# A change to a kernel

A Trainium2 kernel in raw Bass. Each change is traced through the code before it is run; then its result is given, and at the end why.

## The inputs

From the reference program:

~~~python
kernel_name = 'mk_seq_preln_d1_jaxref_r8_2ebc8a'
_drawn_inputs = setup_inputs
def setup_inputs(seed: int=0):
    np.random.seed(seed)
    _w = jnp.asarray
    def _L0_attn_setup():
        import jax, jax.numpy as jnp
        import numpy as np
        HIDDEN = 256
        N_HEADS = 16
        HEAD_DIM = HIDDEN // N_HEADS
        def rotate_half(x):
            x1, x2 = jnp.split(x, 2, axis=-1)
            return jnp.concatenate([-x2, x1], axis=-1)
        key = jax.random.key(seed)
        k0, k1, k2, k3, k4 = jax.random.split(key, 5)
        B, S = (1, 256)
        scale = 1.0 / np.sqrt(HIDDEN)
        return {'hidden_states': jax.random.normal(k0, (B, S, HIDDEN), dtype=jnp.float32), 'Wq': jax.random.normal(k1, (HIDDEN, HIDDEN), dtype=jnp.float32) * scale, 'Wk': jax.random.normal(k2, (HIDDEN, HIDDEN), dtype=jnp.float32) * scale, 'Wv': jax.random.normal(k3, (HIDDEN, HIDDEN), dtype=jnp.float32) * scale, 'Wo': jax.random.normal(k4, (HIDDEN, HIDDEN), dtype=jnp.float32) * scale, 'gate': jnp.zeros((1, N_HEADS, 1, 1), dtype=jnp.float32)}
    _L0_attn_in = _L0_attn_setup()
    def _L0_ffn_setup():
        import jax, jax.numpy as jnp
        import numpy as np
        B, S, D, H = (4, 256, 256, 1024)
        def fwht(x):
            orig_shape = x.shape
            n = orig_shape[-1]
            x = x.reshape(-1, n)
            h = 1
            while h < n:
                xb = x.reshape(-1, n // (2 * h), 2, h)
                a = xb[:, :, 0, :]
                b = xb[:, :, 1, :]
                x = jnp.stack([a + b, a - b], axis=2).reshape(-1, n)
                h *= 2
            scale = jnp.asarray(1.0 / np.sqrt(n), dtype=x.dtype)
            return (x * scale).reshape(orig_shape)
        key = jax.random.key(seed)
        kx, k1, k2, k3 = jax.random.split(key, 4)
        x = jax.random.normal(kx, (B, S, D), dtype=jnp.float32)
        W1 = jax.random.normal(k1, (H, D), dtype=jnp.float32) * (1.0 / np.sqrt(D))
        W2 = jax.random.normal(k2, (D, H), dtype=jnp.float32) * (1.0 / np.sqrt(H))
        W3 = jax.random.normal(k3, (H, D), dtype=jnp.float32) * (1.0 / np.sqrt(D))
        return {'x': x, 'W1': W1, 'W2': W2, 'W3': W3}
    _L0_ffn_in = _L0_ffn_setup()
    _d = {'L0_attn_hidden_states': _L0_attn_in['hidden_states'], 'L0_attn_Wq': _L0_attn_in['Wq'], 'L0_attn_Wk': _L0_attn_in['Wk'], 'L0_attn_Wv': _L0_attn_in['Wv'], 'L0_attn_Wo': _L0_attn_in['Wo'], 'L0_attn_gate': _L0_attn_in['gate'], 'L0_ffn_W1': _L0_ffn_in['W1'], 'L0_ffn_W2': _L0_ffn_in['W2'], 'L0_ffn_W3': _L0_ffn_in['W3']}
    _x0 = _d['L0_attn_hidden_states']
    _d['L0_attn_hidden_states'] = jax.random.normal(jax.random.fold_in(jax.random.key(seed), 1), (4, 256, 256), dtype=_x0.dtype)
    del _x0
    return _d
def setup_inputs(seed=0):
    import zlib
    import numpy as np
    out = dict(_drawn_inputs(seed))
    spreads = {'L0_attn_gate': (0.0, 2.0)}
    factors = {}
    for name, (base, spread) in spreads.items():
        noise = np.random.default_rng([zlib.crc32(name.encode()), seed]).standard_normal(out[name].shape)
        drawn = base * np.exp(spread * noise) if base else spread * noise
        out[name] = jnp.asarray(drawn.astype(out[name].dtype))
    for name, factor in factors.items():
        out[name] = (out[name] * factor).astype(out[name].dtype)
    return out
~~~

## The kernel

This version passes the check below. Parts that the changes do not touch are left out, as marked.

~~~python
from contextlib import ExitStack
import numpy as np
import concourse.bass as bass
from concourse import mybir
F32 = mybir.dt.float32
F32R = mybir.dt.float32r
ALU = mybir.AluOpType
ACT = mybir.ActivationFunctionType
AX = mybir.AxisListType
P = 128
NB, S, D = 4, 256, 256
NH, HD = 16, 16
FF = 1024
TT = S // P
DC = D // P
FC = FF // P
NG = NH // 4
HH = NH // DC
STRIP = 32
VW = HD + 1
MAXROW = 64
EPS = 1e-5
SCALE = HD ** -0.5
C_ID, C_HAD, C_COS, C_SIN, C_MASK = 0, P, 2 * P, 2 * P + S, 2 * P + 2 * S
NCONST = C_MASK + HH
# ... lines 26 to 40 left out
def build(nc, x, wqT, wkT, wvT, woT, gate, w1T, w3T, w2T, const, out):
    with ExitStack() as ctx:
        def sb(name, shape, dt=F32):
            return ctx.enter_context(nc.sbuf_tensor(name, shape, dt))
        def sem(name):
            return ctx.enter_context(nc.semaphore(name))
        def bank(name):
            return ctx.enter_context(nc.psum_tensor(name, [P, 2, 256], F32))
        score_bank = [bank("score_bank0"), bank("score_bank1")]
        exp_bank = [bank("exp_bank0"), bank("exp_bank1")]
        pv_bank = bank("pv_bank")
        misc_bank = [bank("misc_bank0"), bank("misc_bank1")]
        down_bank = bank("down_bank")
        xs = sb("xs", [P, NB, TT, D])
        cst = sb("cst", [P, NCONST])
        ident = cst[:, C_ID:C_ID + P]
# ... lines 57 to 63 left out
        w2_raw = narrow_raw[:, :].rearrange("p (c n) -> p c n", c=FC)
        w2_b = wide_raw[:, 1, :, :].rearrange("p c (k n) -> p (c k) n", n=D)
# ... lines 66 to 70 left out
        w13_hi = sb("w13_hi", [P, 2, DC, FF], F32R)
        w13_lo = sb("w13_lo", [P, 2, DC, FF], F32R)
        w2_hi = sb("w2_hi", [P, FC, D], F32R)
        w2_lo = sb("w2_lo", [P, FC, D], F32R)
        wo = sb("wo", [P, NG, D])
        stats = sb("stats", [P, TT, 6])
        mv = sb("mv", [P, TT, 2])
        var_eps = sb("var_eps", [P, TT])
        rstd = sb("rstd", [P, TT])
        mhalf = sb("mhalf", [P, TT])
        xn = sb("xn", [P, TT, D])
        hT_hi = sb("hT_hi", [P, DC, S], F32R)
        hT_lo = sb("hT_lo", [P, DC, S], F32R)
        h2T_hi = sb("h2T_hi", [P, DC, S], F32R)
        h2T_lo = sb("h2T_lo", [P, DC, S], F32R)
# ... lines 86 to 108 left out
        hid_hi = sb("hid_hi", [P, 3, S], F32R)
        hid_lo = sb("hid_lo", [P, 3, S], F32R)
        parts = nc.dram_tensor("parts", [NB, 2, DC, 2, P, S], F32, kind="Internal").ap()
# ... lines 112 to 118 left out
        (ln_stats, ln_mv, ln_ve, ln_rstd, ln_xn, hT_ps, hT_hi_s, hT_lo_s, h2T_ps, h2T_hi_s, h2T_lo_s) = [
            sem(n) for n in ("ln_stats ln_mv ln_ve ln_rstd ln_xn hT_ps hT_hi_s hT_lo_s h2T_ps h2T_hi_s h2T_lo_s").split()]
# ... lines 121 to 130 left out
        (up_ps, tanh_s, gated_s, hid_s, hid_hi_s, hid_lo_s, down_ps, y_s, y_out) = [sem(n) for n in (
            "up_ps tanh_s gated_s hid_s hid_hi_s hid_lo_s down_ps y_s y_out").split()]
        block = ctx.enter_context(nc.Block())
        ROUNDS = range(-1, NB + 1)
        def chunk(b, c):
            return FC * b + c if 0 <= b < NB else None
        def chunk_bank(n):
            return (exp_bank if n % FC in (7, 0, 1, 2) else score_bank)[n % 2]
        def has(b):
            return 0 <= b < NB
        PIECES = (slice(0, 2), slice(2, 3), slice(3, 4))
        NP = len(PIECES)
        LN_ORDER = []
        LN_ORDER.append((1, 0))
        for r in ROUNDS:
            if has(r - 1):
                LN_ORDER.append((2, r - 1))
            if has(r + 2):
                LN_ORDER.append((1, r + 2))
        LN = {key: n for n, key in enumerate(LN_ORDER)}
        def xn_read(n):
            which, b = LN_ORDER[n]
            return (hT_ps if which == 1 else h2T_ps), b + 1
        @block.sync
        def _(sp):
            def xv(ap, b):
                return ap[b].rearrange("(t p) d -> p t d", p=P)
            sp.dma_start(xs[:, 0], xv(x, 0)).then_inc(x_in[0], 16)
            for m, w in enumerate((wqT, wkT)):
                sp.dma_start(wqkv_raw[:, m], w.rearrange("(c p) n -> p c n", p=P)).then_inc(wqkv_in[m], 16)
            sp.dma_start(xs[:, 1], xv(x, 1)).then_inc(x_in[1], 16)
            for m, w in enumerate((w1T, w3T)):
                sp.dma_start(wide_raw[:, m], w.rearrange("(c p) n -> p c n", p=P)).then_inc(w13_in[m], 16)
            sp.wait_ge(wqkv_hi_s, 3)
            sp.wait_ge(wqkv_lo_s, 3)
            sp.dma_start(w2_raw, w2T.rearrange("(c p) n -> p c n", p=P)).then_inc(w2_in, 16)
            for b in range(2, NB):
                sp.dma_start(xs[:, b], xv(x, b)).then_inc(x_in[b], 16)
            sp.wait_ge(wo_zero, 1)
            for j in range(4):
                sp.dma_start(wo[STRIP * j:STRIP * j + HD, :, :],
                             woT.rearrange("(g j e) n -> j e g n", j=4, e=HD)[j]).then_inc(wo_in, 16)
            def write_parts(b, c):
                for half, (t, ready) in enumerate(((part_hi, part_hi_s), (part_lo, part_lo_s))):
                    sp.wait_ge(ready, DC * b + c + 1)
                    sp.dma_start(parts[b, half, c].rearrange("m p n -> p m n"), t[:, c].bitcast(F32)).then_inc(parts_out[c], 16)
            def load_stacks(b, c):
                sp.wait_ge(parts_out[c], 32 * (b + 1))
                if b == 0:
                    sp.wait_ge(stack_zero, 2)
                else:
                    sp.wait_ge(exp_ps, NH * (b - 1) + HH * (c + 1))
                for m, stack, slots in ((0, q_stack, (0, 1, 0)), (1, k_stack, (0, 0, 1))):
                    for s, half in enumerate(slots):
                        sp.dma_start(stack[HD * s:HD * s + HD, HH * c:HH * c + HH, :].bitcast(F32),
                                     parts[b, half, c, m].rearrange("(h d) n -> d h n", d=HD)).then_inc(stack_in[c], 16)
            def load_max(b):
                sp.wait_ge(nm_lo_s, b + 1)
                sp.dma_start(q_stack[MAXROW + 1:MAXROW + 2, :, :].rearrange("o h (t n) -> o (h t) n", t=TT).bitcast(F32),
                             nmT_lo[:].bitcast(F32)).then_inc(maxrow_in, 16)
            def store(b):
                sp.wait_ge(y_s, b + 1)
                sp.dma_start(xv(out, b), xs[:, b]).then_inc(y_out, 16)
            for r in ROUNDS:
                if has(r + 1):
                    for c in range(DC):
                        write_parts(r + 1, c)
                if has(r):
                    load_max(r)
                if has(r + 1):
                    for c in range(DC):
                        load_stacks(r + 1, c)
                if has(r - 2):
                    store(r - 2)
            store(NB - 1)
            sp.wait_ge(y_out, 16 * NB)
            for c in range(DC):
                sp.wait_ge(parts_out[c], 32 * NB)
        @block.scalar
        def _(act):
# ... lines 211 to 215 left out
            for m in range(3):
                act.wait_ge(wqkv_in[m], 16)
                act.activation(wqkv_hi[:, m], wqkv_raw[:, m], ACT.Copy).then_inc(wqkv_hi_s, 1)
            def evac_hT(b):
                act.wait_ge(hT_ps, b + 1)
                if b >= 1:
                    act.wait_ge(v_ps, b)
                act.activation(hT_hi[:], misc_bank[0][:], ACT.Copy).then_inc(hT_hi_s, 1)
            def split_parts(b, c):
                act.wait_ge(rope_sum, DC * b + c + 1)
                if b >= 1:
                    act.wait_ge(parts_out[c], 32 * b)
                act.activation(part_hi[:, c], roped[:, c], ACT.Copy).then_inc(part_hi_s, 1)
            def evac_v(b):
                act.wait_ge(v_ps, b + 1)
                if b < 2:
                    act.wait_ge(v_const, 4)
                else:
                    act.wait_ge(pv_group, NG * (b - 1))
                act.activation(v_strips[b % 2][:, :, :, 0:HD],
                               misc_bank[0][:].rearrange("p t (h e) -> p t h e", e=HD), ACT.Copy).then_inc(v_sb, 1)
            def exp_elu(b):
                act.wait_ge(neg_s, b + 1)
                act.activation(elu, elu, ACT.Exp).then_inc(elu_s, 1)
            def evac_kfT(b):
                act.wait_ge(kfT_ps, b + 1)
                if b >= 1:
                    act.wait_ge(mem_ps, b)
                act.activation(kfT[:], misc_bank[0][:], ACT.Copy).then_inc(kfT_sb, 1)
            def evac_lin(b, u):
                act.wait_ge(lin_ps, 2 * b + u + 1)
                if b == 0:
                    act.wait_ge(w1_lo_s, 1)
                else:
                    act.wait_ge(comb_s, NP * b)
                act.activation(lin[:, 2 * u:2 * u + 2, :], misc_bank[u][:], ACT.Copy).then_inc(lin_sb, 1)
            def split_max(b):
                act.wait_ge(maxT_ps, b + 1)
                if b >= 1:
                    act.wait_ge(maxrow_in, 32 * b)
                act.activation(nmT_hi[:], pv_bank[0:TT * NH, 0, 0:P], ACT.Copy, scale=-1.0).then_inc(nm_hi_s, 1)
                act.wait_ge(nm_hi_s, b + 1)
                act.dma_start(q_stack[MAXROW:MAXROW + 1, :, :].rearrange("o h (t n) -> o (h t) n", t=TT).bitcast(F32),
                              nmT_hi[:].bitcast(F32)).then_inc(maxrow_in, 16)
            def exp_head(b, h):
                act.wait_ge(exp_ps, NH * b + h + 1)
                if NH * b + h >= 8:
                    act.wait_ge(pv_group, (NH * b + h - 8) // 4 + 1)
                act.activation(prob[:, h % 8], exp_bank[h % 2][:], ACT.Exp, scale=SCALE).then_inc(prob_s, 1)
            def evac_att(b, u):
                gs = PIECES[u]
                act.wait_ge(pv_group, NG * b + gs.stop)
                if b >= 1:
                    act.wait_ge(wo_ps, b)
                src = (pv_bank[:], pv_bank[:, 0:1], misc_bank[1][:, 0:1])[u]
                act.activation(att[:, gs, :], src, ACT.Copy).then_inc(att_sb, 1)
            def evac_h2T(b):
                act.wait_ge(h2T_ps, b + 1)
                if b >= 1:
                    act.wait_ge(up_ps, FC * b)
                act.activation(h2T_hi[:], pv_bank[:], ACT.Copy).then_inc(h2T_hi_s, 1)
            def ffn_tanh(n):
                act.wait_ge(up_ps, n + 1)
                if n == 0:
                    act.wait_ge(w1_lo_s, 1)
                if n >= 3:
                    act.wait_ge(hid_hi_s, n - 2)
                    act.wait_ge(hid_lo_s, n - 2)
                act.activation(ffn_work[n % 3], chunk_bank(n)[:, 0, :], ACT.Tanh, scale=0.5).then_inc(tanh_s, 1)
            def split_hid(n):
                act.wait_ge(hid_s, n + 1)
                if n >= 3:
                    act.wait_ge(down_ps, n - 2)
                act.activation(hid_hi[:, n % 3, :], ffn_work[n % 3], ACT.Copy).then_inc(hid_hi_s, 1)
            def ffn_step(n):
                if n is not None:
                    ffn_tanh(n)
                    if n % FC >= 1:
                        split_hid(n - 1)
            def split_wide(m):
                act.wait_ge(w13_in[m], 16)
                act.activation(w13_hi[:, m], wide_raw[:, m], ACT.Copy).then_inc(w13_hi_s, 1)
            def evac_hadamard(u):
                act.wait_ge(had_ps, u + 1)
                act.activation(w2_raw[:, 2 * u:2 * u + 2, :], exp_bank[u % 2][:], ACT.Copy, scale=1.0 / 64).then_inc(had_sb, 1)
            def split_w2():
                act.wait_ge(fly, 6)
                act.activation(w2_hi[:], w2_b, ACT.Copy).then_inc(w2_hi_s, 1)
            evac_hT(0)
            for m in range(2):
                split_wide(m)
            for r in ROUNDS:
                if has(r + 1):
                    split_parts(r + 1, 0)
                if has(r - 2):
                    ffn_tanh(chunk(r - 2, 7))
                if has(r + 1):
                    split_parts(r + 1, 1)
                if has(r - 2):
                    split_hid(chunk(r - 2, 7))
                if has(r - 1):
                    evac_h2T(r - 1)
# ... lines 318 to 362 left out
        def _(pool):
            pool.memset(mhalf[:], -0.5).then_inc(mhalf_set, 1)
            pool.memset(q_stack[:].bitcast(F32), 0.0).then_inc(stack_zero, 1)
            def ln_power(n):
                if n == 0:
                    pool.wait_ge(mhalf_set, 1)
                pool.wait_ge(ln_ve, n + 1)
                if n >= 1:
                    pool.wait_ge(ln_xn, TT * n)
                pool.tensor_tensor(rstd[:], var_eps[:], mhalf[:], ALU.pow).then_inc(ln_rstd, 1)
            def rope_sums(b, c):
                pool.wait_ge(feat_s, b)
                pool.wait_ge(part_hi_s, DC * b)
                pool.wait_ge(part_lo_s, DC * b)
                pool.wait_ge(rope_prod, 4 * b + 2 * c + 2)
                pool.tensor_tensor(roped[:, c], prod[:, 2 * c], prod[:, 2 * c + 1],
                                   (ALU.subtract, ALU.add)[c]).then_inc(rope_sum, 1)
            def low_parts(b):
                for c in range(DC):
                    pool.wait_ge(part_hi_s, DC * b + c + 1)
                    pool.wait_ge(parts_out[c], 32 * b)
                    pool.tensor_tensor(part_lo[:, c], roped[:, c], part_hi[:, c].bitcast(F32), ALU.subtract).then_inc(part_lo_s, 1)
            def negative_part(b):
                pool.wait_ge(rope_sum, DC * (b + 1))
                pool.tensor_scalar(elu, roped[:], 0.0, None, ALU.min).then_inc(neg_s, 1)
            def hid_low(n):
                if n is None:
                    return
                pool.wait_ge(hid_hi_s, n + 1)
                if n >= 3:
                    pool.wait_ge(down_ps, n - 2)
                pool.tensor_tensor(hid_lo[:, n % 3, :], ffn_work[n % 3], hid_hi[:, n % 3, :].bitcast(F32),
                                   ALU.subtract).then_inc(hid_lo_s, 1)
            def norm_linear(b):
                pool.wait_ge(rden_s, (NP + 1) * b + 1)
                v = lin.rearrange("p g n -> p (g n)")
                pool.tensor_tensor(v, v, rden, ALU.mult).then_inc(norm_lin, 1)
# ... lines 400 to 406 left out
            pool.wait_ge(w13_hi_s, 2)
            pool.tensor_tensor(w13_lo[:, 1], wide_raw[:, 1], w13_hi[:, 1].bitcast(F32), ALU.subtract).then_inc(w3_lo_s, 1)
            for r in range(0, NB + 1):
                if has(r + 1):
                    rope_sums(r + 1, 0)
                if has(r - 1):
                    ln_power(LN[(2, r - 1)])
                if has(r + 1):
                    rope_sums(r + 1, 1)
                hid_low(chunk(r - 2, 7))
                if has(r + 1):
                    low_parts(r + 1)
                    negative_part(r + 1)
                hid_low(chunk(r - 1, 0))
                hid_low(chunk(r - 1, 1))
                for c in range(2, FC if r == NB else FC - 1):
                    hid_low(chunk(r - 1, c))
                    if c == 3 and has(r + 2):
                        ln_power(LN[(1, r + 2)])
                    if c == 4 and has(r):
                        norm_linear(r)
                if r == 0:
                    pool.wait_ge(w2_hi_s, 1)
                    pool.tensor_tensor(w2_lo[:], w2_b, w2_hi[:].bitcast(F32), ALU.subtract).then_inc(w2_lo_s, 1)
        @block.vector
        def _(dve):
            def zeros_and_ones():
                for k in range(2):
                    dve.memset(v_strips[k][:], 0.0).then_inc(v_const, 1)
                dve.memset(mem[:], 0.0).then_inc(mem_zero, 1)
                dve.wait_ge(v_const, 2)
                for k in range(2):
                    dve.memset(v_strips[k][:, :, :, HD:VW], 1.0).then_inc(v_const, 1)
            def ln_statistics(n):
                which, b = LN_ORDER[n]
                if which == 1:
                    dve.wait_ge(x_in[b], 16)
                else:
                    dve.wait_ge(x2_s, b + 1)
                if n >= 1:
                    dve.wait_ge(ln_mv, TT * n)
                for tt in range(TT):
                    dve.bn_stats(stats[:, tt, :], xs[:, b, tt, :]).then_inc(ln_stats, 1)
                if n >= 1:
                    dve.wait_ge(ln_xn, TT * n)
                for tt in range(TT):
                    dve.wait_ge(ln_stats, TT * n + tt + 1)
                    dve.bn_aggr(mv[:, tt, :], stats[:, tt, :]).then_inc(ln_mv, 1)
                dve.wait_ge(ln_mv, TT * (n + 1))
                if n >= 1:
                    dve.wait_ge(ln_rstd, n)
                dve.tensor_scalar(var_eps[:], mv[:, :, 1], EPS, None, ALU.add).then_inc(ln_ve, 1)
            def ln_normalise(n):
                which, b = LN_ORDER[n]
                dve.wait_ge(ln_rstd, n + 1)
                if n >= 1:
                    dve.wait_ge(*xn_read(n - 1))
                for tt in range(TT):
                    dve.tensor_scalar(xn[:, tt, :], xs[:, b, tt, :], mv[:, tt, 0:1], rstd[:, tt:tt + 1],
                                      ALU.subtract, ALU.mult).then_inc(ln_xn, 1)
            def low_hT(b):
                dve.wait_ge(hT_hi_s, b + 1)
                dve.tensor_tensor(hT_lo[:], misc_bank[0][:], hT_hi[:].bitcast(F32), ALU.subtract).then_inc(hT_lo_s, 1)
            def low_h2T(b):
                dve.wait_ge(h2T_hi_s, b + 1)
                dve.tensor_tensor(h2T_lo[:], pv_bank[:], h2T_hi[:].bitcast(F32), ALU.subtract).then_inc(h2T_lo_s, 1)
            def row_maxima(b, heads):
                for h in heads:
                    n = NH * b + h
                    dve.wait_ge(score_ps, n + 1)
                    if h == 0 and b >= 1:
                        dve.wait_ge(maxT_ps, b)
                    dve.tensor_reduce(rowmax[:, h, :], score_bank[h % 2][:], AX.X, ALU.max).then_inc(rowmax_s, 1)
            def rope_product(b, k):
                if b == 0:
                    dve.wait_ge(const_in, 16)
                else:
                    dve.wait_ge(rope_sum, 2 * b)
                    dve.wait_ge(feat_s, b)
                dve.wait_ge(qk_ps, 2 * (b + 1))
                c, table = ((0, cos2), (1, sin2), (1, cos2), (0, sin2))[k]
                dve.tensor_tensor(prod[:, k], misc_bank[c][:], table, ALU.mult).then_inc(rope_prod, 1)
            def first_rope_sum(c):
                dve.wait_ge(rope_prod, 2 * c + 2)
                dve.tensor_tensor(roped[:, c], prod[:, 2 * c], prod[:, 2 * c + 1],
                                  (ALU.subtract, ALU.add)[c]).then_inc(rope_sum, 1)
            def first_low_parts():
                for c in range(DC):
                    dve.wait_ge(part_hi_s, c + 1)
                    dve.tensor_tensor(part_lo[:, c], roped[:, c], part_hi[:, c].bitcast(F32), ALU.subtract).then_inc(part_lo_s, 1)
            def first_negative_part():
                dve.wait_ge(rope_sum, DC)
                dve.tensor_scalar(elu, roped[:], 0.0, None, ALU.min).then_inc(neg_s, 1)
            def features(b):
                dve.wait_ge(elu_s, b + 1)
                if b >= 1:
                    dve.wait_ge(lin_ps, 2 * b)
                dve.scalar_tensor_tensor(out=feat[:].rearrange("p c m n -> p (c m n)"),
                                         in0=roped[:].rearrange("p c m n -> p (c m n)"), scalar=1.0,
                                         in1=elu.rearrange("p c m n -> p (c m n)"),
                                         op0=ALU.add, op1=ALU.max).then_inc(feat_s, 1)
            def memory_strips(b):
                dve.wait_ge(mem_ps, b + 1)
                if b == 0:
                    dve.wait_ge(mem_zero, 1)
                else:
                    dve.wait_ge(lin_ps, 2 * b)
                for c in range(DC):
                    dve.tensor_tensor(mem[:, c, :, 0:VW],
                                      misc_bank[0][:, c, 0:HH * VW].rearrange("p (h e) -> p h e", e=VW),
                                      mask, ALU.mult).then_inc(mem_sb, 1)
            def weights(b, use):
                n = (NP + 1) * b + use
                groups = slice(0, NG) if use == 0 else PIECES[use - 1]
                cols = slice(groups.start * S, groups.stop * S)
                blocks = den_cols[:, cols].rearrange("p (k n) -> p k n", n=STRIP)
                if use == 0:
                    dve.wait_ge(lin_sb, 2 * (b + 1))
                    src = lin
                    if b == 0:
                        dve.wait_ge(gate_s, 3)
                        dve.wait_ge(fly, 6)
                        dve.wait_ge(had_ps, 4)
                    else:
                        dve.wait_ge(ginv_s, n)
                        dve.wait_ge(norm_att, NP * b)
                else:
                    dve.wait_ge(att_sb, NP * b + use)
                    src = att[:, groups, :]
                    dve.wait_ge(inv_s, n)
                dve.transpose(den_cols[:, cols], src.rearrange("p g n -> p (g n)")).then_inc(dencol_s, 1)
                dve.wait_ge(dencol_s, n + 1)
                if n >= 1:
                    dve.wait_ge(ginv_s, n)
                dve.reciprocal(inv[:, groups].rearrange("p g k -> p (g k)"), blocks[:, :, HD]).then_inc(inv_s, 1)
                dve.wait_ge(inv_s, n + 1)
                if n >= 1:
                    dve.wait_ge(rden_s, n)
                gw = gate2[:, 1 if use == 0 else 0, groups]
                width = [P, groups.stop - groups.start, S // STRIP]
                dve.tensor_tensor(ginv[:, groups], inv[:, groups], gw.unsqueeze(2).broadcast_to(width), ALU.mult).then_inc(ginv_s, 1)
                dve.wait_ge(ginv_s, n + 1)
                if use > 0:
                    dve.wait_ge(norm_lin, b + 1)
                full = [P, width[1] * width[2], STRIP]
                dve.transpose(rden[:, cols].rearrange("p (k n) -> p k n", n=STRIP),
                              ginv[:, groups].rearrange("p g k -> p (g k)").unsqueeze(2).broadcast_to(full)).then_inc(rden_s, 1)
            def combine(b, u):
                weights(b, u + 1)
                dve.wait_ge(rden_s, (NP + 1) * b + u + 2)
                gs = PIECES[u]
                piece = att[:, gs, :].rearrange("p g n -> p (g n)")
                dve.tensor_tensor(piece, piece, rden[:, gs.start * S:gs.stop * S], ALU.mult).then_inc(norm_att, 1)
                dve.wait_ge(norm_att, NP * b + u + 1)
                dve.wait_ge(norm_lin, b + 1)
                dve.tensor_tensor(piece, piece, lin[:, gs, :].rearrange("p g n -> p (g n)"), ALU.add).then_inc(comb_s, 1)
            def first_residual(b):
                dve.wait_ge(wo_ps, b + 1)
                dve.tensor_tensor(xs[:, b], xs[:, b], pv_bank[:], ALU.add).then_inc(x2_s, 1)
            def low_max(b):
                dve.wait_ge(nm_hi_s, b + 1)
                if b >= 1:
                    dve.wait_ge(maxrow_in, 32 * b)
                dve.scalar_tensor_tensor(out=nmT_lo[:], in0=pv_bank[0:TT * NH, 0, 0:P], scalar=-1.0,
                                         in1=nmT_hi[:].bitcast(F32), op0=ALU.mult, op1=ALU.subtract).then_inc(nm_lo_s, 1)
            def ffn_gate(n):
                if n is None:
                    return
                work = ffn_work[n % 3]
                dve.wait_ge(tanh_s, n + 1)
                dve.scalar_tensor_tensor(out=work, in0=work, scalar=1.0, in1=chunk_bank(n)[:, 0, :],
                                         op0=ALU.add, op1=ALU.mult).then_inc(gated_s, 1)
                dve.wait_ge(gated_s, n + 1)
                dve.tensor_tensor(work, work, chunk_bank(n)[:, 1, :], ALU.mult).then_inc(hid_s, 1)
            def second_residual(b):
                dve.wait_ge(down_ps, FC * (b + 1))
                dve.wait_ge(ln_xn, TT * (LN[(2, b)] + 1))
                dve.tensor_tensor(xs[:, b], xs[:, b], down_bank[:], ALU.add).then_inc(y_s, 1)
            def gate_weights():
                dve.wait_ge(gate_exp, 1)
                dve.tensor_scalar(gsum[:], gexp[:], 1.0, None, ALU.add).then_inc(gate_s, 1)
                dve.wait_ge(gate_s, 1)
                dve.reciprocal(gate2[:, 1], gsum[:]).then_inc(gate_s, 1)
                dve.wait_ge(gate_s, 2)
                dve.tensor_scalar(gate2[:, 0], gate2[:, 1], -1.0, 1.0, ALU.mult, ALU.add).then_inc(gate_s, 1)
            def butterfly(s):
                if s == 0:
                    dve.wait_ge(had_sb, 4)
                    dve.wait_ge(w3_lo_s, 1)
                else:
                    dve.wait_ge(fly, 2 * s)
                src, dst = ((w2_raw, w2_b), (w2_b, w2_raw), (w2_raw, w2_b))[s]
                i, o = (v.rearrange("p (o k i) n -> p o k (i n)", k=2, i=4 >> s) for v in (src, dst))
                for k, op in enumerate((ALU.add, ALU.subtract)):
                    dve.tensor_tensor(o[:, :, k], i[:, :, 0], i[:, :, 1], op).then_inc(fly, 1)
            zeros_and_ones()
            ln_statistics(0)
            ln_normalise(0)
            for m in range(3):
                dve.wait_ge(wqkv_hi_s, m + 1)
                dve.tensor_tensor(wqkv_lo[:, m], wqkv_raw[:, m], wqkv_hi[:, m].bitcast(F32), ALU.subtract).then_inc(wqkv_lo_s, 1)
                if m == 0:
                    low_hT(0)
            ln_statistics(1)
# ... lines 611 to 613 left out
                first_rope_sum(c)
            first_low_parts()
            ln_normalise(1)
            first_negative_part()
            low_hT(1)
            dve.wait_ge(w13_hi_s, 1)
            dve.tensor_tensor(w13_lo[:, 0], wide_raw[:, 0], w13_hi[:, 0].bitcast(F32), ALU.subtract).then_inc(w1_lo_s, 1)
            gate_weights()
            features(0)
            butterfly(0)
            memory_strips(0)
            row_maxima(0, (0, 1))
            for r in range(0, NB + 1):
                for h in range(NH):
                    if has(r) and h >= 2:
                        row_maxima(r, (h,))
                    if h == 1 and has(r - 1):
                        combine(r - 1, 2)
                    if 3 <= h < 7 and has(r + 1):
                        rope_product(r + 1, h - 3)
                    if h == 4 and has(r - 1):
                        first_residual(r - 1)
                        ln_statistics(LN[(2, r - 1)])
                    if h == 7:
                        ffn_gate(chunk(r - 2, 7))
                    if h == 5 and has(r - 1):
                        ln_normalise(LN[(2, r - 1)])
                    if h == 9 and has(r - 1):
                        low_h2T(r - 1)
                    if h == 12:
                        ffn_gate(chunk(r - 1, 0))
                if has(r):
                    low_max(r)
                ffn_gate(chunk(r - 1, 1))
                ffn_gate(chunk(r - 1, 2))
                if has(r - 2):
                    second_residual(r - 2)
                if has(r + 2):
                    ln_statistics(LN[(1, r + 2)])
                ffn_gate(chunk(r - 1, 3))
                if r == 0:
                    butterfly(1)
                if has(r + 2):
                    ln_normalise(LN[(1, r + 2)])
                if r == 0:
                    butterfly(2)
                ffn_gate(chunk(r - 1, 4))
                if has(r):
                    weights(r, 0)
                if has(r + 1):
                    features(r + 1)
                ffn_gate(chunk(r - 1, 5))
                if has(r + 2):
                    low_hT(r + 2)
                if has(r):
                    combine(r, 0)
                ffn_gate(chunk(r - 1, 6))
                if has(r + 1):
                    row_maxima(r + 1, (0,))
                if has(r):
                    combine(r, 1)
# ... lines 675 to 680 left out
        def _(pe):
            free = {}
            def claim(bank):
                if bank.name in free:
                    pe.wait_ge(*free[bank.name])
                return bank
            def three(out_ap, lhs, rhs, start, stop, **kw):
                pe.matmul(out_ap, lhs[0], rhs[0], start=start, stop=False, **kw)
                pe.matmul(out_ap, lhs[0], rhs[1], start=False, stop=False, **kw)
                return pe.matmul(out_ap, lhs[1], rhs[0], start=False, stop=stop, **kw)
            def transpose_rows(n):
                which, b = LN_ORDER[n]
                done, reader = ((hT_ps, hT_lo_s), (h2T_ps, h2T_lo_s))[which - 1]
                if n == 0:
                    pe.wait_ge(const_in, 16)
                pe.wait_ge(ln_xn, TT * (n + 1))
                bank = claim(misc_bank[0] if which == 1 else pv_bank)
                for c in range(DC):
                    for tt in range(TT):
                        mm = pe.transpose(bank[:, c, tt * P:tt * P + P], xn[:, tt, c * P:c * P + P], ident)
                mm.then_inc(done, 1)
                free[bank.name] = (reader, b + 1)
            def project_qk(b, part):
                if part == 0:
                    pe.wait_ge(hT_hi_s, b + 1)
                    pe.wait_ge(hT_lo_s, b + 1)
                if part < 2 and b == 0:
                    pe.wait_ge(wqkv_hi_s, part + 1)
                    pe.wait_ge(wqkv_lo_s, part + 1)
                c, m = divmod(part, 2)
                bank = claim(misc_bank[c]) if m == 0 else misc_bank[c]
                cols = slice(c * P, c * P + P)
                for k in range(DC):
                    mm = three(bank[:, m, :], (wqkv_hi[:, m, k, cols], wqkv_lo[:, m, k, cols]),
                               (hT_hi[:, k, :], hT_lo[:, k, :]), k == 0, k == DC - 1)
                if m == 1:
                    mm.then_inc(qk_ps, 1)
                free[bank.name] = (rope_prod, 4 * (b + 1))
            def project_v(b, tt):
                if b == 0:
                    pe.wait_ge(wqkv_hi_s, 3)
                    pe.wait_ge(wqkv_lo_s, 3)
                bank = claim(misc_bank[0]) if tt == 0 else misc_bank[0]
                rows = slice(tt * P, tt * P + P)
                for k in range(DC):
                    mm = three(bank[:, tt, :], (hT_hi[:, k, rows], hT_lo[:, k, rows]),
                               (wqkv_hi[:, 2, k, :], wqkv_lo[:, 2, k, :]), k == 0, k == DC - 1)
                if tt == TT - 1:
                    mm.then_inc(v_ps, 1)
                free[bank.name] = (v_sb, b + 1)
            def scores(b, heads):
                for h in heads:
                    if h % HH == 0:
                        pe.wait_ge(stack_in[h // HH], 96 * (b + 1))
                    bank = claim(score_bank[h % 2])
                    for tt in range(TT):
                        mm = pe.matmul(bank[:, tt, :], q_stack[0:MAXROW, h, tt * P:tt * P + P], k_stack[0:MAXROW, h, :],
                                       start=True, stop=True)
                    mm.then_inc(score_ps, 1)
                    free[bank.name] = (rowmax_s, NH * b + h + 1)
            def transpose_max(b):
                pe.wait_ge(rowmax_s, NH * (b + 1))
                bank = claim(pv_bank)
                pe.transpose(bank[0:TT * NH, 0, 0:P], rowmax[:].rearrange("p h t -> p (h t)"), ident).then_inc(maxT_ps, 1)
                free[bank.name] = (nm_lo_s, b + 1)
            def shifted_scores(b, h):
                if h == 0:
                    pe.wait_ge(maxrow_in, 32 * (b + 1))
                bank = claim(exp_bank[h % 2])
                for tt in range(TT):
                    mm = pe.matmul(bank[:, tt, :], k_stack[:, h, tt * P:tt * P + P], q_stack[:, h, :],
                                   start=True, stop=True)
                mm.then_inc(exp_ps, 1)
                free[bank.name] = (prob_s, NH * b + h + 1)
            def product_v(b, g, tt):
# ... lines 756 to 766 left out
                if tt == TT - 1:
                    mm.then_inc(pv_group, 1)
                free[bank.name] = (att_sb, NP * b + (1, 1, 2, 3)[g])
            def transpose_features(b):
                pe.wait_ge(feat_s, b + 1)
                bank = claim(misc_bank[0])
                for tt in range(TT):
                    for c in range(DC):
                        mm = pe.transpose(bank[:, tt, c * P:c * P + P], feat[:, c, 1, tt * P:tt * P + P], ident)
                mm.then_inc(kfT_ps, 1)
                free[bank.name] = (kfT_sb, b + 1)
            def memory(b):
                pe.wait_ge(kfT_sb, b + 1)
                pe.wait_ge(v_sb, b + 1)
                bank = claim(misc_bank[0])
                for c in range(DC):
                    for tt in range(TT):
                        mm = pe.matmul(bank[:, c, 0:HH * VW], kfT[:, tt, c * P:c * P + P],
                                       v_strips[b % 2][:, tt, HH * c:HH * c + HH, 0:VW],
                                       start=(tt == 0), stop=(tt == TT - 1))
                mm.then_inc(mem_ps, 1)
                free[bank.name] = (mem_sb, 2 * (b + 1))
            def read_memory(b, c):
                pe.wait_ge(mem_sb, 2 * (b + 1))
                bank = claim(misc_bank[c])
                for u in range(2):
                    mm = pe.matmul(bank[:, u, :], mem[:, c, 4 * u:4 * u + 4, :].rearrange("p h e -> p (h e)"),
                                   feat[:, c, 0, :], start=True, stop=True)
                mm.then_inc(lin_ps, 1)
                free[bank.name] = (lin_sb, 2 * b + c + 1)
            def project_out(b, g):
                if g == 0 and b == 0:
                    pe.wait_ge(wo_in, 64)
                pe.wait_ge(comb_s, NP * b + (1, 1, 2, 3)[g])
                bank = claim(pv_bank) if g == 0 else pv_bank
                for tt in range(TT):
                    mm = pe.matmul(bank[:, tt, :], att[:, g, tt * P:tt * P + P], wo[:, g, :],
                                   start=(g == 0 and tt == 0), stop=(g == NG - 1), skip_group_check=True)
                if g == NG - 1:
                    mm.then_inc(wo_ps, 1)
                free[bank.name] = (x2_s, b + 1)
            def ffn_up(n, m):
                if n is None:
                    return
                b, c = divmod(n, FC)
                if m == 0 and c == 0:
                    if b == 0:
                        pe.wait_ge(w13_hi_s, 2)
                        pe.wait_ge(w1_lo_s, 1)
                        pe.wait_ge(w3_lo_s, 1)
                    pe.wait_ge(h2T_hi_s, b + 1)
                    pe.wait_ge(h2T_lo_s, b + 1)
                bank = claim(chunk_bank(n)) if m == 0 else chunk_bank(n)
                cols = slice(c * P, c * P + P)
                for k in range(DC):
                    mm = three(bank[:, m, :], (w13_hi[:, m, k, cols], w13_lo[:, m, k, cols]),
                               (h2T_hi[:, k, :], h2T_lo[:, k, :]), k == 0, k == DC - 1)
                if m == 1:
                    mm.then_inc(up_ps, 1)
                free[bank.name] = (hid_s, n + 1)
            def ffn_down(n):
                if n is None:
                    return
                b, c = divmod(n, FC)
                if n == 0:
                    pe.wait_ge(w2_hi_s, 1)
                    pe.wait_ge(w2_lo_s, 1)
                pe.wait_ge(hid_hi_s, n + 1)
                pe.wait_ge(hid_lo_s, n + 1)
                bank = claim(down_bank) if c == 0 else down_bank
                for tt in range(TT):
                    rows = slice(tt * P, tt * P + P)
                    mm = three(bank[:, tt, :], (hid_hi[:, n % 3, rows], hid_lo[:, n % 3, rows]),
                               (w2_hi[:, c, :], w2_lo[:, c, :]), c == 0 and tt == 0, c == FC - 1,
                               skip_group_check=True)
                mm.then_inc(down_ps, 1)
                free[bank.name] = (y_s, b + 1)
            def hadamard(u):
                if u == 0:
                    pe.wait_ge(w2_in, 16)
                bank = claim(exp_bank[u % 2])
                for k in range(2):
                    mm = pe.matmul(bank[:, k, :], had, w2_raw[:, 2 * u + k, :], start=True, stop=True)
                mm.then_inc(had_ps, 1)
                free[bank.name] = (had_sb, u + 1)
            UP_AT = ((),) * 10 + ((0,), (1,), (2,), (3,), (4,), (5,))
            UP_IN_EXP = {0: (4, 0), 1: (4, 1), 3: (5, 0), 4: (5, 1), 8: (6, 0), 11: (6, 1)}
            DOWN_IN_EXP = {2: 2, 7: 3, 12: 4}
            transpose_rows(0)
            for part in range(4):
                project_qk(0, part)
            for tt in range(TT):
                project_v(0, tt)
            transpose_rows(1)
            for u in range(4):
                hadamard(u)
            transpose_features(0)
            memory(0)
            scores(0, (0, 1))
            for r in range(0, NB + 1):
                for h in range(NH):
                    if has(r) and h >= 2:
                        scores(r, (h,))
                    if h < 4 and has(r + 1):
                        project_qk(r + 1, h)
                    if 1 <= h < 5 and has(r - 1):
                        project_out(r - 1, h - 1)
                    if h in (9, 10) and has(r + 1):
                        project_v(r + 1, h - 9)
                    if h == 8 and has(r - 1):
                        transpose_rows(LN[(2, r - 1)])
                    if h in (5, 6):
                        ffn_up(chunk(r - 2, 7), h - 5)
                    if h == 11:
                        ffn_down(chunk(r - 2, 7))
# ... lines 882 to 918 left out
def kernel(L0_attn_hidden_states, L0_attn_Wq, L0_attn_Wk, L0_attn_Wv, L0_attn_Wo, L0_attn_gate,
# ... lines 920 to 922 left out
    def turned(w):
        return np.ascontiguousarray(np.asarray(w).T)
# ... lines 925 to 933 left out
    aps = [nc.dram_tensor(f"in_{n}", a.shape, F32, kind="ExternalInput").ap() for n, a in arrays.items()]
    out = nc.dram_tensor("out_y", (NB, S, D), F32, kind="ExternalOutput").ap()
# ... lines 936 to 939 left out
~~~

## The check

Each version is built for the chip and then run in the instruction-level simulator with its race detector on. The run must end, and the outputs must be finite and agree with the reference within bounds. A version can fail by a data race, a semaphore race, a deadlock, NaN or inf, wrong values, a read of memory that it has not written, or a refusal by the build. The simulator fills memory that was never written with NaN and refuses most reads of bytes that still belong to an earlier tile.

## Change 1, to the kernel above

~~~diff
--- before.py
+++ after.py
@@ -151,6 +151,16 @@
         def xn_read(n):
             which, b = LN_ORDER[n]
             return (hT_ps if which == 1 else h2T_ps), b + 1
+        def butterfly(engine, s):
+            if s == 0:
+                engine.wait_ge(had_sb, 4)
+                engine.wait_ge(w3_lo_s, 1)
+            else:
+                engine.wait_ge(fly, 2 * s)
+            src, dst = ((w2_raw, w2_b), (w2_b, w2_raw), (w2_raw, w2_b))[s]
+            i, o = (v.rearrange("p (o k i) n -> p o k (i n)", k=2, i=4 >> s) for v in (src, dst))
+            for k, op in enumerate((ALU.add, ALU.subtract)):
+                engine.tensor_tensor(o[:, :, k], i[:, :, 0], i[:, :, 1], op).then_inc(fly, 1)
         @block.sync
         def _(sp):
             def xv(ap, b):
@@ -269,6 +279,9 @@
                     act.wait_ge(wo_ps, b)
                 src = (pv_bank[:], pv_bank[:, 0:1], misc_bank[1][:, 0:1])[u]
                 act.activation(att[:, gs, :], src, ACT.Copy).then_inc(att_sb, 1)
+            def evac_x2(b):
+                act.wait_ge(ln_stats, TT * (LN[(2, b)] + 1))
+                act.activation(xs[:, b], pv_bank[:], ACT.Copy).then_inc(x2_s, 1)
             def evac_h2T(b):
                 act.wait_ge(h2T_ps, b + 1)
                 if b >= 1:
@@ -305,6 +318,8 @@
             for m in range(2):
                 split_wide(m)
             for r in ROUNDS:
+                if has(r - 1):
+                    evac_x2(r - 1)
                 if has(r + 1):
                     split_parts(r + 1, 0)
                 if has(r - 2):
@@ -416,6 +431,9 @@
                 hid_low(chunk(r - 2, 7))
                 if has(r + 1):
                     low_parts(r + 1)
+                if r == 0:
+                    butterfly(pool, 0)
+                if has(r + 1):
                     negative_part(r + 1)
                 hid_low(chunk(r - 1, 0))
                 hid_low(chunk(r - 1, 1))
@@ -442,11 +460,12 @@
                 if which == 1:
                     dve.wait_ge(x_in[b], 16)
                 else:
-                    dve.wait_ge(x2_s, b + 1)
+                    dve.wait_ge(wo_ps, b + 1)
+                src = xs[:, b] if which == 1 else pv_bank
                 if n >= 1:
                     dve.wait_ge(ln_mv, TT * n)
                 for tt in range(TT):
-                    dve.bn_stats(stats[:, tt, :], xs[:, b, tt, :]).then_inc(ln_stats, 1)
+                    dve.bn_stats(stats[:, tt, :], src[:, tt, :]).then_inc(ln_stats, 1)
                 if n >= 1:
                     dve.wait_ge(ln_xn, TT * n)
                 for tt in range(TT):
@@ -458,6 +477,8 @@
                 dve.tensor_scalar(var_eps[:], mv[:, :, 1], EPS, None, ALU.add).then_inc(ln_ve, 1)
             def ln_normalise(n):
                 which, b = LN_ORDER[n]
+                if which == 2:
+                    dve.wait_ge(x2_s, b + 1)
                 dve.wait_ge(ln_rstd, n + 1)
                 if n >= 1:
                     dve.wait_ge(*xn_read(n - 1))
@@ -560,9 +581,6 @@
                 dve.wait_ge(norm_att, NP * b + u + 1)
                 dve.wait_ge(norm_lin, b + 1)
                 dve.tensor_tensor(piece, piece, lin[:, gs, :].rearrange("p g n -> p (g n)"), ALU.add).then_inc(comb_s, 1)
-            def first_residual(b):
-                dve.wait_ge(wo_ps, b + 1)
-                dve.tensor_tensor(xs[:, b], xs[:, b], pv_bank[:], ALU.add).then_inc(x2_s, 1)
             def low_max(b):
                 dve.wait_ge(nm_hi_s, b + 1)
                 if b >= 1:
@@ -580,7 +598,7 @@
                 dve.tensor_tensor(work, work, chunk_bank(n)[:, 1, :], ALU.mult).then_inc(hid_s, 1)
             def second_residual(b):
                 dve.wait_ge(down_ps, FC * (b + 1))
-                dve.wait_ge(ln_xn, TT * (LN[(2, b)] + 1))
+                dve.wait_ge(x2_s, b + 1)
                 dve.tensor_tensor(xs[:, b], xs[:, b], down_bank[:], ALU.add).then_inc(y_s, 1)
             def gate_weights():
                 dve.wait_ge(gate_exp, 1)
@@ -589,16 +607,6 @@
                 dve.reciprocal(gate2[:, 1], gsum[:]).then_inc(gate_s, 1)
                 dve.wait_ge(gate_s, 2)
                 dve.tensor_scalar(gate2[:, 0], gate2[:, 1], -1.0, 1.0, ALU.mult, ALU.add).then_inc(gate_s, 1)
-            def butterfly(s):
-                if s == 0:
-                    dve.wait_ge(had_sb, 4)
-                    dve.wait_ge(w3_lo_s, 1)
-                else:
-                    dve.wait_ge(fly, 2 * s)
-                src, dst = ((w2_raw, w2_b), (w2_b, w2_raw), (w2_raw, w2_b))[s]
-                i, o = (v.rearrange("p (o k i) n -> p o k (i n)", k=2, i=4 >> s) for v in (src, dst))
-                for k, op in enumerate((ALU.add, ALU.subtract)):
-                    dve.tensor_tensor(o[:, :, k], i[:, :, 0], i[:, :, 1], op).then_inc(fly, 1)
             zeros_and_ones()
             ln_statistics(0)
             ln_normalise(0)
@@ -620,9 +628,8 @@
             dve.tensor_tensor(w13_lo[:, 0], wide_raw[:, 0], w13_hi[:, 0].bitcast(F32), ALU.subtract).then_inc(w1_lo_s, 1)
             gate_weights()
             features(0)
-            butterfly(0)
+            row_maxima(0, (0, 1))
             memory_strips(0)
-            row_maxima(0, (0, 1))
             for r in range(0, NB + 1):
                 for h in range(NH):
                     if has(r) and h >= 2:
@@ -632,7 +639,6 @@
                     if 3 <= h < 7 and has(r + 1):
                         rope_product(r + 1, h - 3)
                     if h == 4 and has(r - 1):
-                        first_residual(r - 1)
                         ln_statistics(LN[(2, r - 1)])
                     if h == 7:
                         ffn_gate(chunk(r - 2, 7))
@@ -652,11 +658,11 @@
                     ln_statistics(LN[(1, r + 2)])
                 ffn_gate(chunk(r - 1, 3))
                 if r == 0:
-                    butterfly(1)
+                    butterfly(dve, 1)
                 if has(r + 2):
                     ln_normalise(LN[(1, r + 2)])
                 if r == 0:
-                    butterfly(2)
+                    butterfly(dve, 2)
                 ffn_gate(chunk(r - 1, 4))
                 if has(r):
                     weights(r, 0)
@@ -794,14 +800,18 @@
                                    feat[:, c, 0, :], start=True, stop=True)
                 mm.then_inc(lin_ps, 1)
                 free[bank.name] = (lin_sb, 2 * b + c + 1)
+            def residual_in(b):
+                bank = claim(pv_bank)
+                for tt in range(TT):
+                    pe.matmul(bank[:, tt, :], ident, xs[:, b, tt, :], start=(tt == 0), stop=False, skip_group_check=True)
             def project_out(b, g):
                 if g == 0 and b == 0:
                     pe.wait_ge(wo_in, 64)
                 pe.wait_ge(comb_s, NP * b + (1, 1, 2, 3)[g])
-                bank = claim(pv_bank) if g == 0 else pv_bank
+                bank = pv_bank
                 for tt in range(TT):
                     mm = pe.matmul(bank[:, tt, :], att[:, g, tt * P:tt * P + P], wo[:, g, :],
-                                   start=(g == 0 and tt == 0), stop=(g == NG - 1), skip_group_check=True)
+                                   start=False, stop=(g == NG - 1), skip_group_check=True)
                 if g == NG - 1:
                     mm.then_inc(wo_ps, 1)
                 free[bank.name] = (x2_s, b + 1)
@@ -815,12 +825,15 @@
                         pe.wait_ge(w1_lo_s, 1)
                         pe.wait_ge(w3_lo_s, 1)
                     pe.wait_ge(h2T_hi_s, b + 1)
-                    pe.wait_ge(h2T_lo_s, b + 1)
                 bank = claim(chunk_bank(n)) if m == 0 else chunk_bank(n)
                 cols = slice(c * P, c * P + P)
                 for k in range(DC):
-                    mm = three(bank[:, m, :], (w13_hi[:, m, k, cols], w13_lo[:, m, k, cols]),
-                               (h2T_hi[:, k, :], h2T_lo[:, k, :]), k == 0, k == DC - 1)
+                    for w in (w13_hi, w13_lo):
+                        pe.matmul(bank[:, m, :], w[:, m, k, cols], h2T_hi[:, k, :], start=(k == 0 and w is w13_hi), stop=False)
+                if m == 0 and c == 0:
+                    pe.wait_ge(h2T_lo_s, b + 1)
+                for k in range(DC):
+                    mm = pe.matmul(bank[:, m, :], w13_hi[:, m, k, cols], h2T_lo[:, k, :], start=False, stop=(k == DC - 1))
                 if m == 1:
                     mm.then_inc(up_ps, 1)
                 free[bank.name] = (hid_s, n + 1)
@@ -832,13 +845,15 @@
                     pe.wait_ge(w2_hi_s, 1)
                     pe.wait_ge(w2_lo_s, 1)
                 pe.wait_ge(hid_hi_s, n + 1)
-                pe.wait_ge(hid_lo_s, n + 1)
                 bank = claim(down_bank) if c == 0 else down_bank
                 for tt in range(TT):
-                    rows = slice(tt * P, tt * P + P)
-                    mm = three(bank[:, tt, :], (hid_hi[:, n % 3, rows], hid_lo[:, n % 3, rows]),
-                               (w2_hi[:, c, :], w2_lo[:, c, :]), c == 0 and tt == 0, c == FC - 1,
-                               skip_group_check=True)
+                    for w in (w2_hi, w2_lo):
+                        pe.matmul(bank[:, tt, :], hid_hi[:, n % 3, tt * P:tt * P + P], w[:, c, :],
+                                  start=(c == 0 and tt == 0 and w is w2_hi), stop=False, skip_group_check=True)
+                pe.wait_ge(hid_lo_s, n + 1)
+                for tt in range(TT):
+                    mm = pe.matmul(bank[:, tt, :], hid_lo[:, n % 3, tt * P:tt * P + P], w2_hi[:, c, :],
+                                   start=False, stop=(c == FC - 1), skip_group_check=True)
                 mm.then_inc(down_ps, 1)
                 free[bank.name] = (y_s, b + 1)
             def hadamard(u):
@@ -861,14 +876,16 @@
             for u in range(4):
                 hadamard(u)
             transpose_features(0)
+            scores(0, (0, 1))
             memory(0)
-            scores(0, (0, 1))
             for r in range(0, NB + 1):
                 for h in range(NH):
                     if has(r) and h >= 2:
                         scores(r, (h,))
                     if h < 4 and has(r + 1):
                         project_qk(r + 1, h)
+                    if h == 0 and has(r - 1):
+                        residual_in(r - 1)
                     if 1 <= h < 5 and has(r - 1):
                         project_out(r - 1, h - 1)
                     if h in (9, 10) and has(r + 1):
~~~

### Trace

1. Hunks in order.
 - `butterfly(engine, s)` moves to block scope (`w2_raw`, `w2_b`, `fly`).
 - New ACT `evac_x2` copies `pv_bank` to `xs[:, b]` after `ln_stats`, increments `x2_s`, and sits at the head of each ACT round.
 - Pool runs `butterfly(pool, 0)` at r = 0, between `low_parts(1)` and `negative_part(1)`.
 - `ln_statistics` for LN2 reads `pv_bank` after `wo_ps`; `ln_normalise` for LN2 waits `x2_s`.
 - `first_residual` goes; `second_residual` swaps its `ln_xn` wait for `x2_s`.
 - DVE runs `row_maxima(0, (0, 1))` before `memory_strips(0)` and keeps butterflies 1 and 2.
 - PE gains `residual_in`; `project_out` loses its claim and its start flag.
 - `ffn_up` and `ffn_down` put the hi products first and wait for the lo half later.
 - PE runs `scores(0, (0, 1))` before `memory(0)`.

2. Butterfly 0 on Pool: inputs. `engine.wait_ge(had_sb, 4)` covers all four evacuations into `w2_raw`, and each followed its `had_ps`. The write goes to `w2_b` = `wide_raw[:, 1]`. Its readers were ACT `split_wide(1)`, covered by Pool's `w13_hi_s` 2, and Pool's own `w13_lo[:, 1]` subtraction, covered by `w3_lo_s` 1. For s = 0 the views are [128, 1, 1024] F32 in SBUF, legal on GpSimd; each core stays on its own partitions.

3. Butterfly handoff. Pool takes `fly` to 2; DVE `butterfly(dve, 1)` waits `fly` 2, then takes it to 4; butterfly 2 waits 4 and ends at 6. DVE adds nothing before its wait for 2, so only Pool's increments can meet that wait. `weights(0, 0)` and `split_w2` still wait 6. Could something have leaned on DVE's earlier waits for `had_sb` and `w3_lo_s`? Printed users of these regions wait for themselves: `lin` and `ffn_work` on `w1_lo_s`, `den_cols`/`rden` on `fly` 6 and `had_ps` 4, `ffn_up` on `w3_lo_s`. The alias lines for `elu`, `prod` and others are left out. `negative_part(1)` on Pool already ran with no order against butterflies 1 and 2 on DVE, so an overlap of `elu` with these regions would already have been a race there.

4. Can Pool reach butterfly 0 before DVE needs it? Pool at r = 0 runs `rope_sums(1, 0)`, `rope_sums(1, 1)` and `low_parts(1)`. These need `rope_prod` up to 8, made by DVE at h = 3..6, then ACT `split_parts(1, c)` at the head of its round 0, and `parts_out[c]` 32 from batch 0. DVE asks for `fly` 2 only after the h loop. `had_sb` 4 used to be required before DVE's round 0, hence before ACT could pass `split_parts(1, 0)`, so the unseen `evac_hadamard` calls come earlier in ACT's stream. No cycle.

5. PE start. `scores(0, (0, 1))` needs `stack_in[0]` 96, which comes from `split_parts(0)`, `first_low_parts` and the SP loads; none needs `memory(0)`. DVE's reversed pair matches: two heads use two score banks, then `memory_strips(0)` waits `mem_ps` 1. `features(0)` still precedes both, so `transpose_features(0)` is fed.

6. `residual_in(b)` operands. `ident` was loaded before `transpose_rows(0)` (`const_in`). For `xs[:, b]`, PE has no `x_in` wait, but it waited `ln_xn` for LN1 of b, raised by DVE after `dve.wait_ge(x_in[b], 16)`. The product `ident.T @ xs` is [128, 256] F32, half a bank, with F32 operands.

7. PSUM flags. `pv_bank` is [P, 2, 256] F32, one 2 KiB bank. In residual_in tt = 0 starts and clears the bits of the whole bank; tt = 1 finds clear bits and overwrites; `project_out` with `start=False` then adds to both halves, the last at g = 3. This is what the Trainium skill's PSUM page describes: a first matmul clears a whole bank per quadrant, and later ones add or overwrite by the bit. Between h = 0 and h = 4 PE otherwise runs `project_qk` (misc banks) and `scores` (score banks); `ffn_up` begins at h = 5. Nothing else opens `pv_bank`.

8. The moved claim. `residual_in` claims `pv_bank`, last marked by `product_v` with an `att_sb` value; `product_v` is partly left out, but `evac_att` shows pieces 0 and 1 from `pv_bank` and piece 2 from `misc_bank[1]`. DVE runs `combine(r-1, 1)` in round r-1, so the needed evacuation is not in a later DVE phase. The old claim at h = 1 waited for the same thing.

9. Does `evac_x2` at the head of ACT's round deadlock? Take r = 1, b = 0. It needs `ln_stats` for LN[(2, 0)], raised by DVE at h = 4 after `wo_ps` 1. That needs `combine(0, 2)` at h = 1, hence `att_sb` 3 from ACT. Is `evac_att(0, 2)` behind `evac_x2`? In the starting kernel `split_parts(2, 0)` needed `rope_product(2, 0)` at DVE h = 3, after that combine, so `evac_att(0, 2)` had to precede `split_parts`, the first statement of the round body; it lies in the previous round. `project_qk(2, ·)` needs `hT_hi_s`; DVE's `low_hT(2)` sits in round 0, so that ACT work precedes too. Beyond counts raised in the previous round, DVE's rope products at h = 3, 4 need PE only. A middle trip r = 3 is alike; at r = 4 the split and rope work is absent and `wo_ps` 4 still follows `combine(3, 2)`.

10. After `evac_x2`: `ln_normalise` at h = 5 needs `x2_s` and `ln_rstd`. Pool's `ln_power` follows `rope_sums(r+1, 0)`, fed by k = 0, 1 at h = 3, 4. `split_parts` then follows on ACT. This closes.

11. Bank and `xs` hazards. `bn_stats` completes both tiles (count 2(n+1)) before ACT reads `pv_bank`, so no collision of the two engines. PE's next write, `transpose_rows` at h = 8, claims `x2_s` b+1. ACT overwrites `xs[:, b]` after PE's identity read, ordered by `wo_ps` through DVE's `ln_stats`. Shapes [P, 2, 256] agree.

12. The wait dropped from `second_residual`: does DVE still finish reading `xs[:, b]` in `ln_normalise` before writing? `down_ps` 8(b+1) comes from PE, which earlier waited `ln_xn` TT*(n+1) in `transpose_rows`. The order survives through PE, and `x2_s` covers ACT's write.

13. `ffn_up`: the `h2T_lo_s` wait at chunk 0, m = 0 precedes every lo read; `start` fires once per m, and m = 1 starts after m = 0 is complete. `ffn_down`: one start at c = 0, tt = 0, the first hi product; tt = 1 overwrites; lo terms add after `hid_lo_s` n+1. The three products are unchanged, and `down_ps` rides the last one.

14. Weighing: no fault found. The riskiest access is ACT's in-place write of `xs[:, b]` from `pv_bank`, closed by `act.wait_ge(ln_stats, TT * (LN[(2, b)] + 1))` together with DVE's `wo_ps` wait. The remaining doubt lies in omitted ACT and PE lines. A pass is forecast.

Verdict before the run: it passes the check (chance of passing: 88 in 100).

### Result

The version passed the check.

## Why change 1 passed

A near version failed with a data race:

~~~text
PsumBankConflict: PSUM bank conflict (core 0): DVE READ(pv_bank) and the earlier Activation READ(pv_bank) both use PSUM bank 4, partitions 0-31, and nothing orders them: the earlier instruction is Activation instruction #51 and engine DVE is only synchronized with Activation instructions through #49.
Prior Instruction I-300 : ACT Activation wait:S[wo_ps]>=1 out=[dt.float32@xs_set:[[2048, 128], [1, 512]]] in=[dt.float32@pv_bank_set:[[512, 128], [1, 512]], 0, 1, 0] func=ActivationFunctionType.Copy  update:S[x2_s]++1
Current Instruction I-1211 : DVE BNStats wait:S[ln_mv]>=6 out=[dt.float32@stats_set:[[12, 128], [1, 6]]] in=[dt.float32@pv_bank_set:[[512, 128], [1, 256]]]  update:S[ln_stats]++1
~~~

From that version to this one:

~~~diff
--- before.py
+++ after.py
@@ -281,5 +281,5 @@
                 act.activation(att[:, gs, :], src, ACT.Copy).then_inc(att_sb, 1)
             def evac_x2(b):
-                act.wait_ge(wo_ps, b + 1)
+                act.wait_ge(ln_stats, TT * (LN[(2, b)] + 1))
                 act.activation(xs[:, b], pv_bank[:], ACT.Copy).then_inc(x2_s, 1)
             def evac_h2T(b):
@@ -456,7 +456,4 @@
                 for k in range(2):
                     dve.memset(v_strips[k][:, :, :, HD:VW], 1.0).then_inc(v_const, 1)
-            def rows(n):
-                which, b = LN_ORDER[n]
-                return xs[:, b] if which == 1 else pv_bank
             def ln_statistics(n):
                 which, b = LN_ORDER[n]
@@ -465,5 +462,5 @@
                 else:
                     dve.wait_ge(wo_ps, b + 1)
-                src = rows(n)
+                src = xs[:, b] if which == 1 else pv_bank
                 if n >= 1:
                     dve.wait_ge(ln_mv, TT * n)
@@ -481,9 +478,11 @@
             def ln_normalise(n):
                 which, b = LN_ORDER[n]
+                if which == 2:
+                    dve.wait_ge(x2_s, b + 1)
                 dve.wait_ge(ln_rstd, n + 1)
                 if n >= 1:
                     dve.wait_ge(*xn_read(n - 1))
                 for tt in range(TT):
-                    dve.tensor_scalar(xn[:, tt, :], rows(n)[:, tt, :], mv[:, tt, 0:1], rstd[:, tt:tt + 1],
+                    dve.tensor_scalar(xn[:, tt, :], xs[:, b, tt, :], mv[:, tt, 0:1], rstd[:, tt:tt + 1],
                                       ALU.subtract, ALU.mult).then_inc(ln_xn, 1)
             def low_hT(b):
~~~

It could most easily have broken at `pv_bank`, which ACT and DVE both read once `project_out` is done. In `ln_statistics` DVE waits `wo_ps`, then runs two `bn_stats` on `pv_bank`, each incrementing `ln_stats`. ACT's `evac_x2` waits `TT * (LN[(2, b)] + 1)`. `LN[(2, 0)]` is 3, so batch 0 waits for 8, which is reached only when both LN2 `bn_stats` have completed. The normalising read has moved to `xs[:, b]`, behind `x2_s`, so it cannot pass ACT's write. PE's next write to the bank claims `x2_s`.

The near version had `act.wait_ge(wo_ps, b + 1)`, the same event that released DVE. The message names that pair: ACT I-300, waiting `S[wo_ps]>=1`, and DVE BNStats I-1211, waiting `S[ln_mv]>=6`, which is `TT * n` for n = 3. Both read bank 4 and nothing orders them. Its `ln_normalise` also read `pv_bank`, through `rows(n)`, without waiting `x2_s`; likely a second unordered pair, which the message does not name.

The deciding rule is in the message: unordered reads by two engines of one bank and partition group conflict. The Trainium skill's PSUM page agrees and reports the collision on trn2 for ScalarE reads against VectorE reads.

The trace in hindsight. The forecast was right. Two trace steps are false in part. Step 9 calls r = 3 alike, but `has(r + 1)` is already false there, so that round has no `split_parts` or rope work; what puts `evac_att(2, 2)` before it on ACT is `ffn_tanh(chunk(1, 7))`, the first statement of that round in the starting kernel, whose `up_ps` PE raises only after `project_out(2, 3)`. Step 3 says that `negative_part(1)` had no order against butterfly 2, but Pool runs `ln_power(LN[(1, 2)])` after `negative_part(1)`, and DVE's `ln_normalise(LN[(1, 2)])` waits for that `ln_rstd` before butterfly 2. Step 11 decided it: `bn_stats` "completes both tiles (count 2(n+1)) before ACT reads `pv_bank`". For batch 0, n = 3 gives 8, which matches ACT's wait. Step 10 adds that `ln_normalise` needs `x2_s`, and step 12 rightly finds `ln_xn` still ordered through PE and `down_ps`. Step 3 (buffer aliases), step 4 (place of `evac_hadamard`), step 7 ("Nothing else opens `pv_bank`"), step 8 (`product_v`) and step 9 (place of `evac_att`) rest partly on left-out lines or on inference from the earlier kernel. The pass settles those doubts for the simulator only.

To carry over. When a PSUM evacuation moves to another engine while the old engine still reads the bank, check that the two readers are ordered against each other, and not merely both after the matmul.
